# A change to a kernel

A Trainium2 kernel in raw Bass. Each change is traced through the code before it is run; then its result is given, and at the end why.

## The inputs

The reference program's inputs, by name, type and shape:

~~~text
x: float32 [3125, 256]
src: int32 [50000]
dst: int32 [50000]
edge_attr_128: float32 [50000, 128]
edge_attr_16: float32 [50000, 16]
edge_attr_64: float32 [50000, 64]
edge_weight1: float32 [50000, 1]
L0_gnn_W_in2f: float32 [256, 256]
L0_gnn_Wf1: float32 [64, 256]
L0_gnn_bf1: float32 [256]
L0_gnn_Wf2: float32 [256, 256]
L0_gnn_bf2: float32 [256]
L0_gnn_Wo1: float32 [256, 256]
L0_gnn_bo1: float32 [256]
L0_gnn_Wo2: float32 [256, 256]
L0_gnn_bo2: float32 [256]
L0_ffn_router_w: float32 [8, 256]
L0_ffn_w1: float32 [8, 256, 256]
L0_ffn_b1: float32 [8, 256]
L0_ffn_w2: float32 [8, 256, 256]
L0_ffn_b2: float32 [8, 256]
L1_gnn_W_l: float32 [256, 256]
L1_gnn_b_l: float32 [256]
L1_gnn_W_r: float32 [256, 256]
L1_gnn_b_r: float32 [256]
L1_gnn_W_e: float32 [16, 256]
L1_gnn_att: float32 [4, 64]
L1_gnn_W_res: float32 [256, 256]
L1_gnn_bias: float32 [256]
L1_ffn_Wg: float32 [256, 8]
L1_ffn_bg: float32 [8]
L1_ffn_W1: float32 [8, 256, 1024]
L1_ffn_b1: float32 [8, 1024]
L1_ffn_W2: float32 [8, 1024, 256]
L1_ffn_b2: float32 [8, 256]
L2_gnn_W1: float32 [256, 128]
L2_gnn_b1: float32 [128]
L2_gnn_W2: float32 [128, 64]
L2_gnn_b2: float32 [64]
L2_gnn_W3: float32 [64, 128]
L2_gnn_b3: float32 [128]
L2_gnn_W4: float32 [128, 256]
L2_gnn_b4: float32 [256]
L2_ffn_Wr: float32 [256, 8]
L2_ffn_br: float32 [8]
L2_ffn_W1: float32 [8, 256, 256]
L2_ffn_b1: float32 [8, 256]
L2_ffn_g1: float32 [8, 256]
L2_ffn_be1: float32 [8, 256]
L2_ffn_m1: float32 [8, 256]
L2_ffn_v1: float32 [8, 256]
L2_ffn_W2: float32 [8, 256, 256]
L2_ffn_b2: float32 [8, 256]
L2_ffn_g2: float32 [8, 256]
L2_ffn_be2: float32 [8, 256]
L2_ffn_m2: float32 [8, 256]
L2_ffn_v2: float32 [8, 256]
L2_ffn_Wo: float32 [8, 256, 256]
L2_ffn_bo: float32 [8, 256]
L3_gnn_Wn: float32 [256, 256]
L3_gnn_bn: float32 [256]
L3_gnn_We: float32 [256, 128]
L3_gnn_be: float32 [256]
L3_gnn_attn: float32 [1, 1, 256]
L3_ffn_gate_w: float32 [256, 8]
L3_ffn_gate_b: float32 [8]
L3_ffn_w1: float32 [8, 256, 1024]
L3_ffn_b1: float32 [8, 1024]
L3_ffn_w2: float32 [8, 1024, 256]
L3_ffn_b2: float32 [8, 256]
~~~

## The kernel

This version passes the check below. Parts that the changes do not touch are left out, as marked.

~~~python
from contextlib import ExitStack
import numpy as np
import concourse.bass as bass
from concourse import mybir
F32 = mybir.dt.float32
I32 = mybir.dt.int32
BF16 = mybir.dt.bfloat16
FP16 = mybir.dt.float16
U16 = mybir.dt.uint16
ALU = mybir.AluOpType
ACT = mybir.ActivationFunctionType
AX = mybir.AxisListType
P = 128
# ... lines 14 to 23 left out
BATCH = 4
# ... lines 25 to 36 left out
SPAN = 512
SPANS = -(-NP // SPAN)
CELLS = NT * SPANS
KEYS = CELLS + 1
# ... lines 41 to 44 left out
def at(tensor, t, width):
    if isinstance(t, int):
        return tensor[:, t * width:(t + 1) * width]
    return tensor[:, bass.ds(t * width, width)]
# ... lines 49 to 56 left out
        self.number, self.far, self.near = at_column, at_column + 1, at_column + 2
# ... lines 58 to 64 left out
    def __init__(self, eng, sem, base=0):
        self.eng, self.sem, self.base, self.n = eng, sem, base, 0
# ... lines 67 to 80 left out
    def sb(self, name, shape, dt=F32):
        return self.ctx.enter_context(self.nc.sbuf_tensor(f"{self.name}_{name}", shape, dt))
    def ps(self, name, shape, dtype=F32):
        return self.ctx.enter_context(self.nc.psum_tensor(f"{self.name}_{name}", shape, dtype))
    def sem(self, name):
        self.sems.append(self.nc.alloc_semaphore(f"{self.name}_{name}"))
        return self.sems[-1]
class Net:
# ... lines 89 to 94 left out
        self.before = s.sb("before", [P, P])
# ... lines 96 to 98 left out
        self.columns = s.sb("columns", [P, P])
# ... lines 100 to 108 left out
        self.tick = s.sem("tick")
# ... lines 110 to 116 left out
    def table(self, width):
        if width not in self.tables:
            self.tables[width] = self.nc.dram_tensor(f"table{width}", [NP, width], F32, kind="Internal").ap()
# ... lines 120 to 122 left out
def column(vector):
    return vector.rearrange("(p o) -> p o", o=1)
# ... lines 125 to 142 left out
        self.ps = s.ps("turn", [P, 2, 512])
# ... lines 144 to 146 left out
        self.tick = s.sem("tick")
# ... lines 148 to 184 left out
    def turn(self, pe, net, q, k, width=D, tick=None):
# ... lines 186 to 244 left out
class Numbering:
    def __init__(self, s, shared, to, near, far, weight):
        self.to, self.near, self.far, self.weight = to, near, far, weight
# ... lines 248 to 260 left out
        t["part"] = s.sb("part", wide, I32)
# ... lines 262 to 266 left out
        t["ps"] = s.ps("ps_sums", [P, 2, 512])
# ... lines 268 to 273 left out
    def vector(self, dve, net):
        to, near, far = self.to, self.near, self.far
        t = {n: (v if n == "ps" else v[:, :]) for n, v in self.t.items()}
        part, blk, counted = t["part"], t["blk"], self.t["counted"]
# ... lines 278 to 345 left out
class CellNumbering:
    COLUMNS = 13
    GROUPS = EC // COLUMNS
    PARTS = 5
    ROWS = EC // PARTS
    OF_PART = ROWS // COLUMNS
    def __init__(self, s, net, shared, to, near, far, weight):
        self.to, self.near, self.far, self.weight, self.t = to, near, far, weight, shared
# ... lines 354 to 361 left out
        self.before = s.sb("cell_before", [P, P], BF16)
        self.ident = s.sb("cell_ident", [P, P], BF16)
        self.one_column = s.sb("cell_one_column", [P, 2 * self.ROWS - 1], BF16)
        self.all = s.sb("cell_all", [P, P], BF16)
        self.hot_left = s.sb("cell_hot_left", [P, KEYS], BF16)
# ... lines 367 to 373 stand in the diff
        self.upto_high = s.sb("cell_upto_high", [self.ROWS, self.PARTS * CELLS], BF16)
        self.upto_low = s.sb("cell_upto_low", [self.ROWS, self.PARTS * CELLS], BF16)
# ... lines 376 to 387 left out
        self.ps = s.ps("cell_ps", [P, 2, 512])
# ... lines 389 to 391 left out
        self.hot_ready = s.sem("cell_hot_ready")
        self.hot_free = s.sem("cell_hot_free")
        self.part_counted = s.sem("cell_part_counted")
        self.part_kept = s.sem("cell_part_kept")
        self.sums_ready = s.sem("cell_sums_ready")
# ... lines 397 to 402 stand in the diff
    def upto_ps(self, c):
# ... lines 404 to 409 stand in the diff
    def keep_part(self, dve, c):
        dve.wait_ge(self.part_counted, c + 1)
        dve.tensor_copy(at(self.of_column, c, CELLS), self.ps[0:self.ROWS, c % 2, 0:CELLS]).then_inc(self.part_kept, 1)
    def hot_group(self, dve, g, b):
        for c in range(self.COLUMNS):
            ins = dve.tensor_scalar(self.hot[b][:, c * KEYS:(c + 1) * KEYS], self.key_row[:, :],
                                    at(self.key, g * self.COLUMNS + c, 1), None, ALU.is_equal)
        ins.then_inc(self.hot_ready, 1)
    def vector(self, dve, net):
        t, to, near, far = self.t, self.to, self.near, self.far
# ... lines 420 to 436 left out
        dve.tensor_scalar(self.hot_left[:, :], self.key_row[:, :], key[:, EC:EC + 1], None, ALU.is_equal).then_inc(self.hot_ready, 1)
        link(dve.memset(self.ones[:, :], 1.0))
        link(dve.tensor_copy(self.steps[:, :], self.six_i[:, :]))
        for i in range(self.PARTS):
            for n in range(self.OF_PART):
                g = i * self.OF_PART + n
                dve.wait_ge(self.hot_free, g + 1)
# ... lines 444 to 448 left out
        link(dve.tensor_copy(self.count[:, :], t["ps"][:, 1, 0:CELLS]))
# ... lines 450 to 473 left out
        for lo, hi, p in ((0, EC, P), (EC, EC + 1, EX)):
            link(dve.tensor_copy(m[0:p, lo:hi, 0], self.weight[0:p, lo:hi]))
            link(dve.tensor_copy(m[0:p, lo:hi, 1], far[0:p, lo:hi]))
            link(dve.tensor_single_scalar(a_i[0:p, lo:hi], near[0:p, lo:hi], P - 1, op=ALU.bitwise_and))
            link(dve.tensor_copy(m[0:p, lo:hi, 2], a_i[0:p, lo:hi]))
# ... lines 479 to 491 stand in the diff
        put_group(0, 0)
# ... lines 493 to 497 left out
        link(dve.tensor_tensor_reduce(self.picked[0][:, 0:CELLS], self.hot_left[:, 0:CELLS], self.upto_left[:, :], 1.0, 0.0,
# ... lines 499 to 518 left out
    def tensor(self, pe, net):
        pe.sem_inc(self.hot_free, 2)
        pe.sem_inc(self.taken, 2)
        pe.wait_ge(self.lhs_ready, 2)
        for i in range(self.PARTS):
            if i >= 2:
                pe.wait_ge(self.part_kept, i - 1)
            for j in range(self.ROWS):
                n, c = divmod(j, self.COLUMNS)
                if c == 0:
                    pe.wait_ge(self.hot_ready, i * self.OF_PART + n + 2)
                ins = pe.matmul(self.ps[0:self.ROWS, i % 2, 0:CELLS], self.one_column[:, self.ROWS - 1 - j:2 * self.ROWS - 1 - j],
                                self.hot[n % 2][:, c * KEYS:c * KEYS + CELLS], start=j == 0, stop=j == self.ROWS - 1)
                if j == self.ROWS - 1:
                    ins.then_inc(self.part_counted, 1)
                    pe.wait_ge(self.part_counted, i + 1)
                    pe.sem_inc(self.hot_free, 1)
                elif c == self.COLUMNS - 1:
                    ins.then_inc(self.hot_free, 1)
        pe.wait_ge(self.part_kept, self.PARTS)
        part = [at(self.of_column, c, CELLS) for c in range(self.PARTS)]
# ... lines 540 to 546 left out
        for d in range(self.PARTS):
            pe.matmul(self.t["ps"][:, 1, 0:CELLS], self.all[0:self.ROWS, :], part[d], start=d == 0, stop=False)
        pe.matmul(self.t["ps"][:, 1, 0:CELLS], self.all[:, :], self.hot_left[:, 0:CELLS], start=False, stop=True).then_inc(self.sums_ready, 1)
        pe.wait_ge(self.upto_ready, 1)
        for j in range(EC):
            g, c = divmod(j, self.COLUMNS)
# ... lines 553 to 564 stand in the diff
        self.columns = (columns,) * ring if isinstance(columns, int) else columns
        self.placed = placed
        assert len(self.columns) == ring and chunks % ring == 0
        self.rec = [s.sb(f"rec_{to.key}{b}", [P, self.columns[b] * to.width]) for b in range(ring)]
        self.pos_at = [s.sb(f"pos_at_{to.key}{b}", [P, self.columns[b]], I32) for b in range(ring)]
# ... lines 570 to 572 left out
        self.tick = s.sem(f"scatter_tick_{to.key}")
# ... lines 574 to 581 left out
    def taken(self, i, b, width):
        start, n = (i * sum(self.columns) + sum(self.columns[0:b]) + self.first) * width, self.columns[b] * width
        return slice(start, start + n) if isinstance(i, int) else bass.ds(start, n)
    def load(self, sp, q, i, b):
        if not isinstance(i, int) or i:
            sp.wait_ge(self.scattered[b], i * 16 * self.columns[b])
        rec = tiled(self.rec[b][:, :], self.to.width)
        for name, w in self.to.fields:
            c = self.to.first[name]
            rows = self.a[name][0:EC * P, :].rearrange("(p j) w -> p (j w)", p=P)
            sp.dma_start(rec[:, :, c:c + w], tiled(rows[:, self.taken(i, b, w)], w)).then_inc(self.loaded[b], 16)
    def scatter(self, pool, q, i, b):
        to = self.to
        pool.wait_ge(self.loaded[b], (i + 1) * 16 * len(to.fields))
        if self.placed is not None:
            pool.wait_ge(self.placed, q + 1)
        pool.sem_inc(self.tick, 1)
        pool.tensor_copy(tiled(self.rec[b][:, :], to.width)[:, :, to.number:to.width],
                         to.meta[:, self.taken(i, b, META)].rearrange("p (j r) -> p j r", r=META)).then_inc(self.copied, 1)
        pool.tensor_copy(self.pos_at[b][:, :], to.pos[:, self.taken(i, b, 1)]).then_inc(self.copied, 1)
        pool.wait_ge(self.copied, 2 * q + 2)
        pool.sem_inc(self.tick, 1)
# ... lines 604 to 606 left out
    def load_left(self, sp):
        for b in range(self.ring if self.chunks else 0):
            sp.wait_ge(self.scattered[b], self.chunks // self.ring * 16 * self.columns[b])
# ... lines 610 to 619 left out
        to = self.to
# ... lines 621 to 637 left out
        for to in (net.by_src, net.by_dst):
# ... lines 639 to 648 left out
def l0_gnn_nodes(net):
# ... lines 650 to 655 left out
    with ExitStack() as ctx:
# ... lines 657 to 668 left out
        ps = s.ps("ps", [P, 2, 512])
# ... lines 670 to 708 left out
        def _(dve):
# ... lines 710 to 716 left out
            dve.sem_inc(net.tick, 1)
# ... lines 718 to 757 left out
def mark_nodes(eng, net, onehot, near):
    wide = [P, BATCH, P]
    return eng.tensor_tensor(tiled(onehot[:, :], P), net.columns[:, :].unsqueeze(1).to_broadcast(wide),
                             near.unsqueeze(2).to_broadcast(wide), ALU.is_equal)
class Gather:
    def __init__(self, s, net, placed, table, width, lo):
        self.net, self.placed, self.table, self.width, self.lo, self.n = net, placed, table, width, lo, placed.width - lo
        self.rec = [s.sb(f"rec{b}", [P, BATCH * self.n]) for b in range(RING)]
        self.idx = [s.sb(f"idx{b}", [P, BATCH], I32) for b in range(RING)]
# ... lines 767 to 772 stand in the diff
        self.rows_free = s.sem("rows_free")
        self.hot_free = s.sem("hot_free")
        self.pool_tick = s.sem("pool_tick")
        self.pe_tick = s.sem("pe_tick")
    def load_batch(self, sp, q, b):
        sp.wait_ge(self.rec_free, q + 1)
        sp.dma_start(tiled(self.rec[b][:, :], self.n), batch_records(self.placed.records, q, self.lo, self.placed.width))\
            .then_inc(self.rec_loaded[b], 16)
    def load(self, sp, more=None):
        with sp.Fori(0, NB // RING) as i:
            for b in range(RING):
                self.load_batch(sp, i * RING + b, b)
# ... lines 785 to 791 stand in the diff
            pool.indirect_dma_start(at(self.rows[b], k, self.width), None, self.table,
                                    bass.IndirectOffsetOnAxis(self.idx[b][:, k:k + 1], 0)).then_inc(self.rows_loaded[b], 16)
    def gather(self, pool):
        with pool.Fori(0, NB // RING) as i:
            for b in range(RING):
                self.gather_batch(pool, i * RING + b, b)
    def column(self, b, c, k=None):
        c -= self.lo
        if k is None:
            return tiled(self.rec[b][:, :], self.n)[:, :, c]
        return self.rec[b][:, k * self.n + c:k * self.n + c + 1]
# ... lines 803 to 821 stand in the diff
    deepest = max(lag for lag, _ in stages)
    assert deepest <= ring and total % ring == 0
    def alone(t):
        for lag, step in stages:
            q = t - lag
            if 0 <= q < total:
                step(q, q // ring, q % ring)
    for t in range(ring):
        alone(t)
    with eng.Fori(0, total // ring - 1) as j:
        for u in range(ring):
            for lag, step in stages:
                b = (u - lag) % ring
                i = j + 1 if u >= lag else j
                step(i * ring + b, i, b)
    for t in range(total, total + deepest):
        alone(t)
# ... lines 839 to 844 left out
        ins = pe.matmul(ps[:, lo:lo + n], net.zeros[:, 0:P], net.zeros[:, 0:n], start=opens, stop=not opens)
# ... lines 846 to 857 left out
def l0_gnn_edges(net):
# ... lines 859 to 861 left out
    with ExitStack() as ctx:
# ... lines 863 to 922 left out
        def _(dve):
# ... lines 924 to 939 left out
            def hide(q, i, b):
# ... lines 941 to 944 left out
            def message(q, i, b):
# ... lines 946 to 960 left out
            def add(q, i, b):
                for k in range(TWO):
                    n = q * TWO + k
                    dve.wait_ge(summed, n + 1)
                    dve.wait_ge(total_ready, n + TWO)
# ... lines 966 to 972 stand in the diff
            pe.wait_ge(loaded, 80)
            pe.wait_ge(cleared, 4 + HC)
# ... lines 975 to 978 left out
            def turn(q, i, b):
                pe.wait_ge(g.rec_loaded[b], i * 16 + 16)
# ... lines 981 to 985 left out
            def hide(q, i, b):
# ... lines 987 to 1002 left out
            def add(q, i, b):
                for k in range(TWO):
                    n = q * TWO + k
                    pe.wait_ge(msg_ready, n + TWO + 1)
                    pe.wait_ge(total_ready, n + 1)
                    for m in range(2):
                        ins = pe.matmul(ps_s[:, k, 0:D], at(g.onehot[b], 2 * k + m, P), at(msg[b], 2 * k + m, D),
                                        start=m == 0, stop=m == 1)
                    ins.then_inc(summed, 1)
                pe.wait_ge(summed, q * TWO + TWO)
                pe.sem_inc(g.hot_free, 1)
# ... lines 1014 to 1046 left out
def l0_gnn_update(net):
# ... lines 1048 to 1050 left out
    with ExitStack() as ctx:
# ... lines 1052 to 1092 left out
        def _(dve):
# ... lines 1094 to 1106 left out
            def hide(t, i, b):
# ... lines 1108 to 1113 left out
            def add(t, i, b):
                dve.wait_ge(updates, UN + t + 1)
                dve.wait_ge(biased, t + 1)
                dve.tensor_tensor(at(net.x, t, D), at(net.x, t, D), ps_m[:, THIRD[b], 0:D], ALU.add).then_inc(added, 1)
            skewed(dve, (0, take), (3, hide), (5, add), ring=UN, total=NT)
        @block.tensor
        def _(pe):
# ... lines 1121 to 1128 left out
            def hide(t, i, b):
# ... lines 1130 to 1163 left out
def moe(net, name, router, bias, layers, last, last_bias):
    nc, a = net.nc, net.a
    with ExitStack() as ctx:
        s = net.scope(name, ctx)
        xT = s.sb("xT", [P, DC * NP])
        logits = s.sb("logits", [P, NT * EXPERTS])
        mix = s.sb("mix", [P, NT * EXPERTS])
        moe_front(net, name, logits, router, xT=xT)
# ... lines 1172 to 1174 left out
def moe_front(net, name, logits, router, keeps_tokens=False, xT=None, xn=None, beside=None):
    nc, a = net.nc, net.a
    by_expert = router.shape[0] == EXPERTS
    with ExitStack() as ctx:
# ... lines 1179 to 1182 left out
        ps = s.ps("ps", [P, 3, 512])
# ... lines 1184 to 1189 left out
        pool_tick = s.sem("pool_tick")
# ... lines 1191 to 1296 left out
def choose(kind, beside=None):
    def stage(net, name, logits, bias, mix):
        nc = net.nc
        with ExitStack() as ctx:
# ... lines 1301 to 1313 left out
            ps = s.ps("ps", [P, 2, 512])
# ... lines 1315 to 1321 left out
            if to:
# ... lines 1323 to 1325 left out
                groups = s.sb("groups", [P, EXPERTS])
# ... lines 1327 to 1458 left out
def moe_bias(net, name, mix, bias, acc):
    nc = net.nc
    with ExitStack() as ctx:
        s = net.scope(name + "b", ctx)
        rows = s.sb("rows", [EXPERTS, D])
        own = [s.sb(f"own{b}", [P, EXPERTS]) for b in range(UN)]
        ownT = [s.sb(f"ownT{b}", [EXPERTS, P]) for b in range(UN)]
        ps_t = s.ps("ps_t", [EXPERTS, 3, 512])
        ps = s.ps("ps", [P, 3, 512])
        loaded = s.sem("loaded")
        taken = s.sem("taken")
# ... lines 1470 to 1473 left out
        tick = s.sem("tick")
# ... lines 1475 to 1486 left out
            def add(t, i, b):
                dve.wait_ge(biases, UN + t + 1)
                dve.tensor_tensor(at(acc, t, D), at(acc, t, D), ps[:, THIRD[b], 0:D], ALU.add).then_inc(added, 1)
# ... lines 1490 to 1513 left out
def moe_experts(net, name, xT, mix, acc, layers, last):
# ... lines 1515 to 1520 left out
    with ExitStack() as ctx:
# ... lines 1522 to 1529 left out
        own = [[s.sb(f"own{l}_{v}", [P, widths[l + 1]]) for v in range(min(2, len(vs)))]
# ... lines 1531 to 1673 left out
class Counting:
    EACH = 12
    HOTS = 3
    HALF = PAIRS // 2
    def __init__(self, s, net, groups):
        self.net, self.placed, self.groups = net, net.by_src, groups
# ... lines 1680 to 1693 left out
        self.near = s.sb("near", [P, 2 * self.run])
        self.far = s.sb("far", [P, 2 * self.run])
# ... lines 1696 to 1803 left out
    def add(self, dve, ps, g, i, b, u):
        n = g * self.EACH + u
        slot = b * self.EACH + u
        dve.wait_ge(self.item_summed, n + self.HOTS + 1)
        dve.wait_ge(self.total_ready, n + 1)
        dve.wait_ge(self.total_stored[b], 16 * self.EACH * (i + 1))
        dve.scalar_tensor_tensor(self.total[slot][:, :], self.total[slot - 1][:, :], self.keep_now[b][:, u:u + 1], ps, ALU.mult, ALU.add)\
            .then_inc(self.total_ready, 1)
# ... lines 1812 to 1820 left out
        self.choices, self.groups, self.capacity = choices, groups, capacity
# ... lines 1822 to 1827 left out
def moe_sparse(net, name, router, bias, kind, choices, groups, w1, b1, func, w2, b2, keeps_tokens=False, counts=False,
               beside=None):
    with ExitStack() as ctx:
        s = net.scope(name, ctx)
        xn = s.sb("xn", [P, NT * D])
        logits = s.sb("logits", [P, NT * EXPERTS])
        to = Dispatch(net, s, choices, groups, kind == "capacity")
        moe_front(net, name, logits, router, keeps_tokens, xn=xn, beside=beside)
# ... lines 1836 to 1840 left out
def moe_scatter(net, name, xn, to, counting):
    nc = net.nc
    with ExitStack() as ctx:
# ... lines 1844 to 1846 left out
            ps = s.ps("ps", [P, 7, 512])
# ... lines 1848 to 1859 left out
        def _(pool):
# ... lines 1861 to 1863 left out
            pool.sem_inc(net.tick, 1)
# ... lines 1865 to 1871 left out
def moe_groups(net, name, to, w1, b1, func, w2, b2, counting, beside=None):
# ... lines 1873 to 1877 left out
    with ExitStack() as ctx:
# ... lines 1879 to 1901 left out
        hidden = s.sem("hidden")
        active = s.sem("active")
        outs = s.sem("outs")
        y_ready = s.sem("y_ready")
        stored = [s.sem(f"stored{b}") for b in range(2)]
        y_free = s.sem("y_free")
        dve_tick = s.sem("dve_tick")
        act_tick = s.sem("act_tick")
        pe_tick = s.sem("pe_tick")
        pool_tick = s.sem("pool_tick")
        scatter = Scatter(s, net, beside, Beside.GROUP, 2, Beside.GROUPS, first=Beside.of_front, last=False) if beside else None
        assert beside is None or to.groups == Beside.GROUPS
        block = ctx.enter_context(nc.Block())
        run = dict(ring=2, total=to.groups)
        def expert_of(eng, g):
# ... lines 1917 to 1938 left out
        def _(pe):
# ... lines 1940 to 1956 left out
            def hide(g, i, b):
# ... lines 1958 to 2022 left out
        def _(dve):
# ... lines 2024 to 2028 left out
            def keep(g, i, b):
                dve.wait_ge(turned, g + 3)
                dve.wait_ge(hidden, (g + 1) * BANKS)
                dve.tensor_copy(xT[b][:, :], ps_t[:, :]).then_inc(xT_ready, 1)
            def put_out(g, i, b, also):
                e = expert_of(dve, g)
                dve.wait_ge(y_free, g + 1)
                dve.sem_inc(dve_tick, 1)
                for t in range(TILES):
                    also(t)
                    dve.wait_ge(outs, (g + 2) * TILES + t + 1)
# ... lines 2040 to 2065 left out
            skewed(dve, (1, count_first), (0, keep), (1, finish), (2, last), **run)
        @block.gpsimd
        def _(pool):
# ... lines 2069 to 2082 stand in the diff
    with ExitStack() as ctx:
        s = net.scope(name + "o", ctx)
# ... lines 2085 to 2088 left out
        step = s.sem("step")
# ... lines 2090 to 2097 left out
        def _(dve):
            if not to.capacity:
                for t in range(NT):
                    if t % UN == 0:
                        dve.wait_ge(gathered[t // UN], 16 * to.choices * UN)
                    for c in range(to.choices):
                        if c:
                            dve.wait_ge(step, t * (to.choices - 1) + c)
                        ins = dve.scalar_tensor_tensor(at(net.x, t, D), at(rows[c], t, D), to.weight[c][:, t:t + 1], at(net.x, t, D),
                                                       ALU.mult, ALU.add)
                        if c < to.choices - 1:
                            ins.then_inc(step, 1)
# ... lines 2110 to 2143 left out
def edge_means(net):
    nc = net.nc
    placed = net.by_dst
# ... lines 2147 to 2149 left out
    with ExitStack() as ctx:
# ... lines 2151 to 2153 left out
        onehot = [s.sb(f"onehot{b}", [P, BATCH * P]) for b in range(RING)]
# ... lines 2155 to 2160 left out
        ps = s.ps("ps", [P, NT * W])
# ... lines 2162 to 2171 left out
        stored = [s.sem(f"stored{b}") for b in range(RING)]
# ... lines 2173 to 2201 left out
            def add(q, i, b):
                blocks = [block_of(pe, placed, q * TWO + k) for k in range(TWO)]
                pe.wait_ge(onehot_ready, q + 1)
                for k in range(BATCH):
                    ins = pe.matmul(at(ps, blocks[k // 2], W), at(onehot[b], k, P), rec[b][:, k * n:k * n + W],
                                    start=False, stop=False)
                pe.wait_ge(third_ready, q + 1)
                pe.wait_ge(kept, q + 1)
                pe.sem_inc(pe_tick, 1)
                for k in range(BATCH):
                    ins = pe.transpose(at(ps_t[:, b, :], k, P), at(parts[b], k, P), ident[:, :])
                ins.then_inc(turned, 1)
# ... lines 2214 to 2235 left out
        def _(dve):
            link = Chain(dve, chain)
            dve.tensor_copy(ident[:, :], net.ident[:, :]).then_inc(ident_ready, 1)
            def hot(q, i, b):
                dve.wait_ge(loaded[b], i * 16 + 16)
                dve.wait_ge(turned, q + 1)
                mark_nodes(dve, net, onehot[b], tiled(rec[b][:, :], n)[:, :, placed.near - lo]).then_inc(onehot_ready, 1)
# ... lines 2243 to 2261 left out
def gat_edges(net, name, heads, each, table, lo, logits_of, tops=None):
# ... lines 2263 to 2265 left out
    UNITS = -(-heads // 2)
    FLUSH = 1 if tops is None else 2
    placed = net.by_dst
    with ExitStack() as ctx:
# ... lines 2270 to 2306 left out
        logits = logits_of(s, g, ps_x, nodehot, logit, logit_ready, nodehot_ready)
# ... lines 2308 to 2319 left out
        def _(dve):
# ... lines 2321 to 2325 left out
            dve.tensor_scalar(fresh[:, :], placed.keep[:, :], -1.0, HUGE, ALU.add, ALU.mult).then_inc(fresh_step, 1)
# ... lines 2327 to 2330 left out
            dve.wait_ge(cleared, 3 if tops is None else 4)
            dve.wait_ge(fresh_step, 1)
            def tops_of(k, h0):
                def step(q, i, b):
                    n = (q * TWO + k) * UNITS + h0 // 2
                    side = (k * UNITS + h0 // 2) % 2
# ... lines 2337 to 2339 left out
                    for h in range(h0, min(h0 + 2, heads)):
                        c = k * heads + h
                        ins = dve.tensor_tensor_reduce(at(masked, side * 2 + h - h0, PAIR), at(ps_row[:, side, :], h - h0, PAIR),
# ... lines 2343 to 2349 stand in the diff
                dve.wait_ge(top_step, n + 1)
                dve.scalar_tensor_tensor(top_at(b, 0), top_at((b - 1) % RING, TWO - 1), fresh[:, bass.ds(n, 1)],
                                         at(tile_top, 0, heads), ALU.add, ALU.max).then_inc(top_step, 1)
            def raise_second(q, i, b):
                n = q * TWO
                dve.wait_ge(topped, (n + TWO) * UNITS + 2)
# ... lines 2356 to 2363 left out
            def fall(q, i, b):
# ... lines 2365 to 2368 left out
            def add(k):
                def step(q, i, b):
                    n = q * TWO + k
                    if k == 0:
                        dve.wait_ge(shrunk, q + 1)
                    dve.wait_ge(summed, n + TWO + 1)
                    dve.wait_ge(flushed, (n + 1) * FLUSH)
                    dve.wait_ge(total_ready, n + TWO)
                    for h in range(heads):
                        own = slice(h * (each + 1), (h + 1) * (each + 1))
# ... lines 2379 to 2389 stand in the diff
            pe.sem_inc(summed, TWO)
            logits.start_tensor(pe)
            def turn(q, i, b):
                pe.wait_ge(g.hot_ready, q + 1)
                pe.wait_ge(nodehot_ready, q + 1)
                for k in range(BATCH):
                    ins = pe.transpose(at(ps_hot, k, P), at(g.onehot[b], k, P), net.ident[:, :])
                ins.then_inc(hot_turned, 1)
            def turn_logits(k):
                def step(q, i, b):
                    pe.wait_ge(logit_ready, q + 1)
                    for h0 in range(0, heads, 2):
                        n = (q * TWO + k) * UNITS + h0 // 2
                        side = (k * UNITS + h0 // 2) % 2
# ... lines 2404 to 2412 left out
            def add(q, i, b):
                for k in range(TWO):
                    n = q * TWO + k
                    pe.wait_ge(weighted_ready, n + 1)
                    pe.wait_ge(total_ready, n + 1)
                    for m in (2 * k, 2 * k + 1):
                        ins = pe.matmul(ps_s[:, k, 0:W], at(g.onehot[b], m, P), at(weighted, m, W), start=m == 2 * k, stop=m > 2 * k)
                    ins.then_inc(summed, 1)
            def spread(q, i, b):
                pe.wait_ge(shrink_ready, q * TWO + TWO)
                for m in range(BATCH):
                    ins = pe.matmul(at(ps_top, m, heads), at(nodehot[b], m, P), top_at(b, m // 2), start=True, stop=True)
                    if m == 0 and (not isinstance(q, int) or q):
                        ins.then_inc(g.hot_free, 1)
# ... lines 2427 to 2431 left out
        def _(act):
# ... lines 2433 to 2436 left out
            act.wait_ge(cleared, 3 if tops is None else 4)
# ... lines 2438 to 2473 left out
class L1Logits:
    SLOPE = 0.2
    def __init__(self, net, xr, att, s, g, ps_x, nodehot, logit, logit_ready, nodehot_ready):
        self.net, self.xr, self.att, self.g = net, xr, att, g
# ... lines 2478 to 2491 left out
        self.tick = s.sem("e_tick")
        self.pool_tick = s.sem("e_pool_tick")
    def load(self, sp):
        sp.dma_start(self.we[:, :], self.net.a["L1_gnn_W_e"]).then_inc(self.loaded, 16)
        sp.wait_ge(self.split_step, 5)
        for n, (_, part) in enumerate(ATTR_PRODUCTS):
            sp.dma_start(self.we_parts[n * 16:(n + 1) * 16, :], self.we_part[part][:, :]).then_inc(self.parts_laid, 16)
# ... lines 2499 to 2506 stand in the diff
        dve.sem_inc(self.x_read, TWO)
        dve.sem_inc(self.g.rec_free, RING)
# ... lines 2509 to 2521 left out
    def tensor(self, pe, q, i, b):
        pe.wait_ge(self.attr_loaded[b], i * 16 + 16)
        pe.wait_ge(self.nodehot_ready, q + 2)
        pe.sem_inc(self.tick, 1)
        for k in range(TWO):
            n = q * TWO + k
            pe.wait_ge(self.x_read, n + 1)
            for m in range(2):
                out = self.ps_x[:, k, m * D:(m + 1) * D]
                pe.matmul(out, at(self.nodehot[b], 2 * k + m, P), at(self.xr, self.block[k], D), start=True, stop=False)
# ... lines 2532 to 2538 stand in the diff
    def bend(self, dve, q, k):
        e = self.e[k][:, :]
        dve.wait_ge(self.x_read, q * TWO + TWO + k + 1)
        dve.scalar_tensor_tensor(e, e, self.SLOPE, e, ALU.mult, ALU.max).then_inc(self.bent, 1)
    def vector_early(self, dve, q, i, b):
        self.g.wait_rows(dve, i, b)
        self.join(dve, q, b, 0)
    def vector_middle(self, dve, q, i, b):
# ... lines 2547 to 2550 left out
    def multiply(self, pool, q):
        for k in range(TWO):
            e = tiled(self.e[k][:, :], D)
            pool.wait_ge(self.bent, q * TWO + k + 1)
            pool.sem_inc(self.pool_tick, 1)
            pool.tensor_tensor(e, e, self.att[:, :].unsqueeze(1).to_broadcast([P, 2, D]), ALU.mult).then_inc(self.times_att, 1)
    def vector_late(self, dve, q, i, b):
# ... lines 2558 to 2576 left out
def l1_nodes(net, xr, res, att, own_logit):
# ... lines 2578 to 2581 left out
    with ExitStack() as ctx:
# ... lines 2583 to 2591 left out
        ps = s.ps("ps", [P, 3, 2 * 512])
# ... lines 2593 to 2598 left out
        stored = s.sem("stored")
# ... lines 2600 to 2731 left out
def gcn_dense(net, hs):
    nc, a = net.nc, net.a
    WIDE = 10
    HALF = SPAN // 2
# ... lines 2736 to 2746 left out
    with ExitStack() as ctx:
# ... lines 2748 to 2759 left out
        ps = s.ps("ps", [P, 2, 512])
# ... lines 2761 to 2774 left out
        taken = s.sem("taken")
# ... lines 2776 to 2823 left out
        def _(pe):
# ... lines 2825 to 2834 left out
            def project(n):
# ... lines 2836 to 2846 left out
                for j, t in enumerate(tiles(g)):
                    out = ps_p[:, n % 2, column_of(c, g, j):column_of(c, g, j) + n_out]
                    own = slice(0, k_in)
                    if halved(c, g):
                        own = slice(j // 2 * k_in, (j // 2 + 1) * k_in)
# ... lines 2852 to 2884 left out
        def _(dve):
# ... lines 2886 to 2890 left out
            def scale(n):
# ... lines 2892 to 2898 left out
                for h in range(2 if halved(c, g) else 1):
                    own, first = slice(h * k_in, (h + 1) * k_in), g * SPAN + h * HALF
# ... lines 2901 to 2981 left out
        ps = s.ps("ps", [P, 3, 512])
# ... lines 2983 to 3022 left out
class L3Logits:
    SLOPE = 0.01
    def __init__(self, net, wide, s, g, ps_x, nodehot, logit, logit_ready, nodehot_ready):
        self.net, self.wide, self.g, self.logit, self.logit_ready = net, wide, g, logit, logit_ready
        self.prod = s.sb("prod", [P, BATCH * P])
        self.edge = s.sb("edge", [P, BATCH])
        self.step = s.sem("e_step")
        self.tick = s.sem("e_tick")
    def load(self, sp):
        pass
    def load_batch(self, sp, q, b):
# ... lines 3034 to 3039 stand in the diff
        dve.sem_inc(self.g.rec_free, RING)
    def start_tensor(self, pe):
        pass
    def start_scalar(self, act):
        pass
    def blocks(self, pe, q):
        pass
# ... lines 3047 to 3053 stand in the diff
        dve.tensor_tensor(self.edge[:, :], self.edge[:, :], tiled(self.g.rows[b][:, :], D + 1)[:, :, D], ALU.add)\
            .then_inc(self.step, 1)
        dve.sem_inc(self.g.rec_free, 1)
    def vector_late(self, dve, q, i, b):
        dve.wait_ge(self.step, 2 * q + 2)
        dve.scalar_tensor_tensor(self.logit[b][:, :], self.edge[:, :], self.SLOPE, self.edge[:, :], ALU.mult, ALU.max)\
            .then_inc(self.logit_ready, 1)
    def vector_early(self, dve, q, i, b):
        if not isinstance(q, int) or q:
            dve.wait_ge(self.logit_ready, q)
        dve.sem_inc(self.tick, 1)
# ... lines 3065 to 3067 left out
        ins.then_inc(self.step, 1)
# ... lines 3069 to 3075 left out
def l3_nodes(net, wide):
# ... lines 3077 to 3079 left out
    with ExitStack() as ctx:
# ... lines 3081 to 3096 left out
        ps = s.ps("ps", [P, 3, 512])
# ... lines 3098 to 3106 left out
        stored = s.sem("stored")
# ... lines 3108 to 3199 left out
        net = Net(nc, arrays, ctx)
# ... lines 3201 to 3203 left out
def store(net, out):
    nc = net.nc
    with ExitStack() as ctx:
        s = net.scope("store", ctx)
        stored = s.sem("stored")
# ... lines 3209 to 3229 left out
~~~

## The check

Each version is built for the chip and then run in the instruction-level simulator with its race detector on. The run must end, and the outputs must be finite and agree with the reference within bounds. A version can fail by a data race, a semaphore race, a deadlock, NaN or inf, wrong values, a read of memory that it has not written, or a refusal by the build. The simulator fills memory that was never written with NaN and refuses most reads of bytes that still belong to an earlier tile. The race detector takes semaphore waits and drains, with what follows from them, as order. Queue order serves between TensorE's matmuls and transposes, except in the row-tile case below; on another engine it does not order a compute instruction's write after an earlier compute instruction's read, whatever the distance. It also counts as data races, when nothing orders them, two engines on one PSUM bank and 32-partition quadrant, reads included; two matmuls from different row tiles of one tiling mode into one bank and quadrant; and two Pool instructions in which different Q7 cores both read or both write the same 16 partitions, the cores being counted from each operand's start partition. A wait on an engine's compute instruction covers its earlier compute instructions. Most reads of SBUF or PSUM bytes last written under another tensor's name are refused, padding included.

## Change 1, to the kernel above

~~~diff
--- before.py
+++ after.py
@@ -367,7 +367,7 @@
         self.hot = [s.sb(f"cell_hot{b}", [P, self.COLUMNS * KEYS], BF16) for b in range(2)]
         self.posf = [s.sb(f"cell_posf{b}", [P, self.COLUMNS]) for b in range(2)]
         self.posf_left = s.sb("cell_posf_left", [P, 1])
-        self.picked = [s.sb(f"cell_picked{b}", [P, KEYS]) for b in range(2)]
+        self.picked = [s.sb(f"cell_picked{b}", [P, KEYS]) for b in range(4)]
         self.of_column = s.sb("cell_of_column", [self.ROWS, self.PARTS * CELLS], BF16)
         self.upto_column = s.sb("cell_upto_column", [self.ROWS, self.PARTS * CELLS])
         self.upto_i = s.sb("cell_upto_i", [self.ROWS, self.PARTS * CELLS], I32)
@@ -397,6 +397,7 @@
         self.upto_ready = s.sem("cell_upto_ready")
         self.run_ready = s.sem("cell_run_ready")
         self.taken = s.sem("cell_taken")
+        self.odd_taken = s.sem("cell_odd_taken")
         self.meta_ready = s.sem("cell_meta_ready")
         self.pos_ready = s.sem("cell_pos_ready")
         self.tick = s.sem("cell_tick")
@@ -404,6 +405,8 @@
         bank = self.ps if c < 4 else self.t["ps"]
         lo = c % 2 * 256
         return bank[:, c // 2 % 2, lo:lo + CELLS]
+    def run_ps(self, j):
+        return self.ps[:, j // 2 % 2, j % 2 * 256:j % 2 * 256 + CELLS]
     def pool(self, pool):
         pool.iota(self.key_row_i[:, :], pattern=[[1, KEYS]], base=0, channel_multiplier=0).then_inc(self.iotas, 1)
         pool.iota(self.six_i[:, :], pattern=[[SPANS - 1, NT], [1, SPANS]], base=0, channel_multiplier=0).then_inc(self.iotas, 1)
@@ -479,13 +482,19 @@
         dve.sem_inc(self.meta_ready, 1)
         def take_group(g, b):
             for c in range(self.COLUMNS):
-                side = (b * self.COLUMNS + c) % 2
-                dve.wait_ge(self.run_ready, g * self.COLUMNS + c + 1)
-                dve.tensor_tensor_reduce(self.picked[side][:, 0:CELLS], self.hot[b][:, c * KEYS:c * KEYS + CELLS],
-                                         self.ps[:, side, 0:CELLS], 1.0, 0.0, ALU.mult, ALU.add,
-                                         self.posf[b][:, c:c + 1]).then_inc(self.taken, 1)
+                j = g * self.COLUMNS + c
+                if j % 2 == 0:
+                    dve.wait_ge(self.run_ready, j // 2 + 1)
+                ins = dve.tensor_tensor_reduce(self.picked[j % 4][:, 0:CELLS], self.hot[b][:, c * KEYS:c * KEYS + CELLS],
+                                               self.run_ps(j), 1.0, 0.0, ALU.mult, ALU.add, self.posf[b][:, c:c + 1])
+                if j % 2:
+                    ins.then_inc(self.taken, 1)
+                elif c == self.COLUMNS - 1:
+                    ins.then_inc(self.odd_taken, 1)
         def put_group(g, b):
-            dve.wait_ge(self.taken, g * self.COLUMNS + self.COLUMNS + 2)
+            dve.wait_ge(self.taken, (g + 1) * self.COLUMNS // 2 + 2)
+            if (g + 1) * self.COLUMNS % 2:
+                dve.wait_ge(self.odd_taken, g // 2 + 1)
             dve.sem_inc(self.tick, 1)
             dve.tensor_copy(at(to.pos, g, self.COLUMNS), self.posf[b][:, :]).then_inc(self.pos_ready, 1)
         take_group(0, 0)
@@ -553,12 +562,15 @@
             i, row = divmod(j, self.ROWS)
             if c == 0:
                 pe.wait_ge(self.hot_ready, g + self.GROUPS + 2)
-            out = self.ps[:, (g % 2 * self.COLUMNS + c) % 2, 0:CELLS]
+            out = self.run_ps(j)
             own = self.ident[0:self.ROWS, row:row + 1].to_broadcast([self.ROWS, P])
-            pe.wait_ge(self.taken, j + 1)
+            if j % 2 == 0:
+                pe.wait_ge(self.taken, j // 2 + 1)
             pe.matmul(out, self.before[:, :], self.hot[g % 2][:, c * KEYS:c * KEYS + CELLS], start=True, stop=False)
             pe.matmul(out, own, at(self.upto_high, i, CELLS), start=False, stop=False)
-            pe.matmul(out, own, at(self.upto_low, i, CELLS), start=False, stop=True).then_inc(self.run_ready, 1)
+            ins = pe.matmul(out, own, at(self.upto_low, i, CELLS), start=False, stop=True)
+            if j % 2:
+                ins.then_inc(self.run_ready, 1)
 class Scatter:
     def __init__(self, s, net, to, columns, ring, chunks, first=0, last=True, placed=None):
         self.to, self.a, self.ring, self.chunks, self.first = to, net.a, ring, chunks, first
@@ -767,6 +779,7 @@
         self.rows = [s.sb(f"rows{b}", [P, BATCH * width]) for b in range(RING)]
         self.onehot = [s.sb(f"onehot{b}", [P, BATCH * P]) for b in range(RING)]
         self.rec_loaded = [s.sem(f"rec_loaded{b}") for b in range(RING)]
+        self.idx_ready = s.sem("idx_ready")
         self.hot_ready = s.sem("hot_ready")
         self.rows_loaded = [s.sem(f"rows_loaded{b}") for b in range(RING)]
         self.rec_free = s.sem("rec_free")
@@ -785,7 +798,7 @@
                 if more is not None:
                     more(sp, i * RING + b, b)
     def gather_batch(self, pool, q, b):
-        pool.wait_ge(self.hot_ready, q + 1)
+        pool.wait_ge(self.idx_ready, q + 1)
         pool.wait_ge(self.rows_free, q + 1)
         pool.sem_inc(self.pool_tick, 1)
         for k in range(BATCH):
@@ -803,19 +816,21 @@
     def columns(self, b, k, c, w):
         c -= self.lo
         return self.rec[b][:, k * self.n + c:k * self.n + c + w]
-    def hot(self, eng, q, i, b, tick=None):
+    def find(self, eng, q, i, b):
+        eng.wait_ge(self.rec_loaded[b], i * 16 + 16)
+        eng.tensor_copy(self.idx[b][:, :], self.column(b, self.placed.far)).then_inc(self.idx_ready, 1)
+    def hot(self, eng, q, i, b):
+        eng.wait_ge(self.hot_free, q + 1)
+        mark_nodes(eng, self.net, self.onehot[b], self.column(b, self.placed.near)).then_inc(self.hot_ready, 1)
+    def hot_tiles(self, eng, q, i, b, tick):
         eng.wait_ge(self.rec_loaded[b], i * 16 + 16)
         eng.wait_ge(self.hot_free, q + 1)
-        if tick is not None:
-            eng.sem_inc(tick, 1)
-            eng.tensor_copy(self.idx[b][:, :], self.column(b, self.placed.far))
-            for k in range(BATCH):
-                ins = eng.tensor_scalar(at(self.onehot[b], k, P), self.net.columns[:, :], self.column(b, self.placed.near, k),
-                                        None, ALU.is_equal)
-            ins.then_inc(self.hot_ready, 1)
-            return
-        eng.tensor_copy(self.idx[b][:, :], self.column(b, self.placed.far))
-        mark_nodes(eng, self.net, self.onehot[b], self.column(b, self.placed.near)).then_inc(self.hot_ready, 1)
+        eng.sem_inc(tick, 1)
+        eng.tensor_copy(self.idx[b][:, :], self.column(b, self.placed.far)).then_inc(self.idx_ready, 1)
+        for k in range(BATCH):
+            ins = eng.tensor_scalar(at(self.onehot[b], k, P), self.net.columns[:, :], self.column(b, self.placed.near, k),
+                                    None, ALU.is_equal)
+        ins.then_inc(self.hot_ready, 1)
     def wait_rows(self, eng, i, b):
         eng.wait_ge(self.rows_loaded[b], i * 16 * BATCH + 16 * BATCH)
 def skewed(eng, *stages, ring=RING, total=NB):
@@ -966,7 +981,8 @@
                     dve.wait_ge(flushed, n + 1)
                     dve.scalar_tensor_tensor(total[k][:, :], total[1 - k][:, :], g.placed.keep[:, bass.ds(n, 1)],
                                              ps_s[:, k, 0:D], ALU.mult, ALU.add).then_inc(total_ready, 1)
-            skewed(dve, (0, lambda q, i, b: g.hot(dve, q, i, b)), (2, message), (1, hide), (3, add))
+            skewed(dve, (0, lambda q, i, b: g.find(dve, q, i, b)), (1, lambda q, i, b: g.hot(dve, q, i, b)),
+                   (3, message), (2, hide), (4, add))
         @block.tensor
         def _(pe):
             pe.sem_inc(g.hot_free, RING)
@@ -2069,14 +2085,17 @@
             def store(g, i, b):
                 if beside:
                     scatter.scatter(pool, g, i, b)
+                if not isinstance(g, int) or g:
+                    pool.wait_ge(stored[1 - b], (i + b) * 16)
+                    pool.sem_inc(y_free, 1)
                 pool.wait_ge(y_ready, (g + 2) * TILES)
                 pool.sem_inc(pool_tick, 1)
                 pool.dma_start(to.outputs[bass.ds(g * SLICE, SLICE), :].rearrange("(t p) d -> p t d", p=P),
                                tiled(y[b][:, :], D)).then_inc(stored[b], 16)
-                pool.wait_ge(stored[b], i * 16 + 16)
-                pool.sem_inc(y_free, 1)
             pool.sem_inc(y_free, 2)
             skewed(pool, (0, store), **run)
+            for b in range(2):
+                pool.wait_ge(stored[b], 16 * (to.groups // 2))
 def moe_combine(net, name, to):
     nc = net.nc
     LARGEST = float(np.finfo(np.float32).max)
@@ -2343,7 +2362,7 @@
                                                        at(outside[b], k, PAIR), 1.0, -HUGE, ALU.add, ALU.max,
                                                        tile_top[:, c:c + 1])
                     ins.then_inc(topped, 1)
-                return 3, step
+                return 4, step
             def raise_first(q, i, b):
                 n = q * TWO
                 dve.wait_ge(topped, (n + 1) * UNITS + 2)
@@ -2379,11 +2398,12 @@
                         ins = dve.scalar_tensor_tensor(total[k][:, own], total[1 - k][:, own], shrink[b][:, k * heads + h:k * heads + h + 1],
                                                        ps_s[:, k, own], ALU.mult, ALU.add)
                     ins.then_inc(total_ready, 1)
-                return 4, step
+                return 5, step
             units = [tops_of(k, h0) for k in range(TWO) for h0 in range(0, heads, 2)]
-            early, middle, late, hot = ((2, lambda q, i, b, part=part: part(dve, q, i, b)) for part in logits.vector_steps())
-            ends = ((3, fall), add(0), late, add(1)) if UNITS > 1 else (late, (0, hot[1]), (3, fall), add(0), add(1))
-            skewed(dve, *units[:UNITS + 1], (3, raise_first), *units[UNITS + 1:], early, (3, raise_second), middle, *ends)
+            early, middle, late, find, hot = ((lag, lambda q, i, b, part=part: part(dve, q, i, b)) for lag, part in
+                                              zip((3, 3, 3, 0, 1), logits.vector_steps()))
+            ends = ((4, fall), add(0), late, add(1)) if UNITS > 1 else (late, hot, (4, fall), add(0), add(1))
+            skewed(dve, find, *units[:UNITS + 1], (4, raise_first), *units[UNITS + 1:], early, (4, raise_second), middle, *ends)
         @block.tensor
         def _(pe):
             pe.sem_inc(g.hot_free, RING)
@@ -2499,8 +2519,10 @@
     def load_batch(self, sp, q, b):
         sp.dma_start(self.attrT[b][:, :], self.net.attr_parts[bass.ds(q * P, P), :]).then_inc(self.attr_loaded[b], 16)
     def gather(self, pool):
-        skewed(pool, (0, lambda q, i, b: self.g.hot(pool, q, i, b, self.pool_tick)), (0, lambda q, i, b: self.g.gather_batch(pool, q, b)),
+        skewed(pool, (0, lambda q, i, b: self.g.hot_tiles(pool, q, i, b, self.pool_tick)), (0, lambda q, i, b: self.g.gather_batch(pool, q, b)),
                (2, lambda q, i, b: self.multiply(pool, q)))
+    def find(self, dve, q, i, b):
+        pass
     def hot(self, dve, q, i, b):
         pass
     def start_vector(self, dve):
@@ -2532,7 +2554,7 @@
                 ins = pe.matmul(out, at(self.attrT[b], 2 * k + m, P), self.we_parts[:, :], start=False, stop=True)
             ins.then_inc(self.sums, 1)
     def vector_steps(self):
-        return self.vector_early, self.vector_middle, self.vector_late, self.hot
+        return self.vector_early, self.vector_middle, self.vector_late, self.find, self.hot
     def join(self, dve, q, b, k):
         dve.wait_ge(self.sums, q * TWO + k + 1)
         dve.tensor_tensor(self.e[k][:, :], self.ps_x[:, k, 0:2 * D], at(self.g.rows[b], k, 2 * D), ALU.add).then_inc(self.x_read, 1)
@@ -3034,6 +3056,8 @@
         pass
     def gather(self, pool):
         self.g.gather(pool)
+    def find(self, dve, q, i, b):
+        self.g.find(dve, q, i, b)
     def hot(self, dve, q, i, b):
         self.g.hot(dve, q, i, b)
     def start_vector(self, dve):
@@ -3047,7 +3071,7 @@
     def tensor(self, pe, q, i, b):
         pass
     def vector_steps(self):
-        return self.vector_early, self.vector_middle, self.vector_late, self.hot
+        return self.vector_early, self.vector_middle, self.vector_late, self.find, self.hot
     def vector_middle(self, dve, q, i, b):
         self.g.wait_rows(dve, i, b)
         dve.wait_ge(self.step, 2 * q + 1)
~~~

### Trace

1. Hunks in order.
 - `picked` grows from 2 to 4 tiles of `[P, KEYS]`. A semaphore `odd_taken` is added.
 - `run_ps(j)` is added: bank `j//2%2`, half `j%2*256`.
 - `take_group`/`put_group` count `run_ready` and `taken` per pair of columns; `odd_taken` covers an odd tail.
 - The PE loop waits `taken` at even j and increments `run_ready` at odd j.
 - Gather: `idx_ready` is added, `gather_batch` waits on it, and `hot` splits into `find`, `hot` and `hot_tiles`.
 - l0 edges: `find` at lag 0, the other stages one later.
 - `store` in `moe_groups`: the wait on `stored` and the `y_free` increment move to the next trip, with a final wait.
 - gat edges: lags 3→4, 4→5, 2→3, with `find` first. L1Logits and L3Logits get `find`.

2. PSUM slots of the pairs. j=0: bank 0, columns 0..; j=1: bank 0, columns 256..; j=2 and 3: bank 1; j=4: bank 0. Does the `start=True` of j=1 destroy j=0? The Trainium skill's PSUM page says that `first_mm` clears has_written bits over the bank, not data. Column 0's three matmuls are finished by then, since the PE issues j=0 whole before j=1 and matmuls complete in order. The sum of j=0 stays. `upto_ps` already puts `CELLS` columns at offset 256, so the halves fit.

3. Reuse of a bank. `pe.sem_inc(self.taken, 2)`; at j=0 the wait is 1, at j=2 it is 2, at j=4 it is 3. The third unit comes from DVE's j=1 instruction, which also covers j=0 before it. PE therefore writes bank 0 only after both reads. At j=26 the wait is 14, meaning 12 pairs taken, through j=23; bank 13%2=1 was last read by pair 11, j=22 and 23. DVE reads pair p only after `run_ready` p+1, given at the odd column. No bank is shared at one time.

4. `picked[j % 4]`: j=4 writes tile 0, last written at j=0. DVE's wait `run_ready` 3 follows PE's wait on `taken` 3, so j=0 and j=1 are complete. j=5 has no wait of its own, but the one before j=4 covers tile 1. At j=13, tile 1 was last used at j=9; the wait at j=12 for 7 follows PE's `taken` 7, meaning pairs 0 to 4, so j=9 is included. The growth is 2·KEYS·4 bytes, small.

5. `put_group`. g=0: `13//2 + 2` = 8, six pairs, through j=11; `13 % 2` is 1, so `odd_taken` 1 covers j=12. g=1: 26//2+2 = 15, pair 12, j=25. g=2: 39//2+2 = 21, j≤37, and `odd_taken` 2 for j=38. All of `posf` is ordered. Rewriting `posf[b]` at g+2 follows `put_group(g+1)`, whose wait is on instructions issued after the copy of g.

6. Tail and look-ahead. At j=12 DVE waits for pair 6, which needs PE's j=13, which waits `hot_ready` for group 1. Is hot group 1 issued before `take_group(0, 0)`? The lines that build the second-pass hots (450-473 and 493-497) are left out, so this stays open. If it were issued after, the kernel would hang. Likewise, an odd EC would leave the last even column without an increment; EC is left out. EC is 65·OF_PART, so an even OF_PART is needed. Whether `g` is always a Python int, as `self.picked[j % 4]` requires, also rests on 493-497; the printed call `take_group(0, 0)` is an int.

7. Hots in the new order. DVE's read of `hot[1]` at j=13 has no wait directly before it. The wait at j=12 on pair 6 follows PE's wait on `hot_ready` for group 1, so that hot is written. PE's reads of group g's hot end before DVE passes the last wait of that group, so a later overwrite is ordered.

8. `find` without `hot_free`. It writes `idx[b]`; the earlier gather of q-RING may still be reading it? It waits `rec_loaded[b]`, whose load waits `rec_free` q+1. In L3, `vector_middle` gives `rec_free` after `wait_rows`, so the gather of q-RING has landed. For l0 the `rec_free` line is left out; message(q-RING), at trip q-RING+3, comes before find(q) in DVE order whenever RING is at least 4, and it depends on the gathered rows if the unseen lines read as the stage names say.

9. `hot` lost its `rec_loaded` wait. `find(q)` on the same engine, one trip earlier, makes that wait first. `gather_batch` reads only `idx`, and `idx_ready` sits on the copy. In L1, Pool's `hot_tiles` keeps both waits and increments `idx_ready` on its copy; Pool then waits q+1 for it before the DMA.

10. Lags. In l0 and gat every VectorE stage but `find` moved by one, so all old relations among these stages hold, the stage order in a trip included. `assert deepest <= ring` now needs RING ≥ 5 in gat. RING is left out. In the passing code hot(q) at trip q waited on `hot_free` q+1, met by spread(q-RING+1), which waits `shrink_ready`. If that follows `fall`, at trip q-RING+4 and after hot in its trip, RING was already at least 5.

11. `store`. g=0: skipped, an int 0. g=1 (i=0, b=1): waits `stored[0]` ≥ 16. g=2 (i=1, b=0): `stored[1]` ≥ 16. g=3: `stored[0]` ≥ 32. These are the DMA of g-1 each time. `put_out(g)` needs `y_free` g+1 from base 2, so g-1 increments, that is the one in store(g-1), after the DMA of g-2: the last user of `y[b]`. That increment precedes store(g-1)'s wait on `y_ready`, so no cycle forms. The last trip leaves one DMA outstanding, and the closing waits `16 * (to.groups // 2)` cover both.

12. Weighing. No printed line gives a failure. The remaining exposures are hidden constants and look-ahead: a hang at j=12 or at an odd EC, or a build stop on `assert deepest <= ring`. The riskiest new access is `find`'s write of `idx[b]`, closed in L3 by the `rec_loaded` wait through `rec_free`. The forecast is a pass, with a hang as the next candidate.

Verdict before the run: it passes the check (chance of passing: 73 in 100).

### Result

The version passed the check. It also gave the right result on a Trainium2 chip.

## Why change 1 passed

A near version failed with a data race:

~~~text
RaceCondition: Single-core race (core 0)
WRITE(l0n_cell_picked0) without proper synchronization with prior op WRITE(l0n_cell_picked0) which is DVE instruction #484, but this WRITE is only synchronized with DVE instructions through #483.
Prior Instruction I-945 : DVE TENSOR_TENSOR_REDUCE wait:S[l0n_cell_run_ready]>=1 out=[dt.float32@l0n_cell_picked0_set:[[176, 128], [1, 175]], dt.float32@l0n_cell_posf0_set:[[13, 128], [1, 1]]] in=[dt.bfloat16@l0n_cell_hot0_set:[[2288, 128], [1, 175]], dt.float32@l0n_cell_ps_set:[[1024, 128], [1, 175]], 0, 1] isa_opcode=174 verify=True op_name=TENSOR_TENSOR_REDUCE rd1_en=True subdim=0 shape=CustomDveShape.TTSS imm2=0.0 row=1 perf_max=0 stateful=False 
[cut]
~~~

From that version to this one (the hunks that bear on the fault; 3 others are left out):

~~~diff
--- before.py
+++ after.py
@@ -368,5 +368,5 @@
         self.posf = [s.sb(f"cell_posf{b}", [P, self.COLUMNS]) for b in range(2)]
         self.posf_left = s.sb("cell_posf_left", [P, 1])
-        self.picked = [s.sb(f"cell_picked{b}", [P, KEYS]) for b in range(2)]
+        self.picked = [s.sb(f"cell_picked{b}", [P, KEYS]) for b in range(4)]
         self.of_column = s.sb("cell_of_column", [self.ROWS, self.PARTS * CELLS], BF16)
         self.upto_column = s.sb("cell_upto_column", [self.ROWS, self.PARTS * CELLS])
@@ -486,5 +486,5 @@
                 if j % 2 == 0:
                     dve.wait_ge(self.run_ready, j // 2 + 1)
-                ins = dve.tensor_tensor_reduce(self.picked[j % 2][:, 0:CELLS], self.hot[b][:, c * KEYS:c * KEYS + CELLS],
+                ins = dve.tensor_tensor_reduce(self.picked[j % 4][:, 0:CELLS], self.hot[b][:, c * KEYS:c * KEYS + CELLS],
                                                self.run_ps(j), 1.0, 0.0, ALU.mult, ALU.add, self.posf[b][:, c:c + 1])
                 if j % 2:
~~~

The place most easily broken is the scratch output `self.picked`, rewritten on the Vector engine, where under the stated check a write needs a wait or an explicit drain that covers the earlier write. `take_group` now waits once per pair.

With four tiles, j=4 returns to tile 0, last written at j=0. Before it DVE waits `run_ready` for 3. PE gives that third unit after `pe.wait_ge(self.taken, j // 2 + 1)` with j=4, a wait for 3. `taken` starts at 2, so the third unit is DVE's own j=1 instruction, which covers j=0. The line that keeps this right is `self.picked[j % 4]` with `range(4)`.

The near version had `self.picked[j % 2]`. There j=2 rewrites tile 0 after a wait for `run_ready` 2. PE's j=2 waits for `taken` 2, which `pe.sem_inc(self.taken, 2)` already meets, so nothing orders j=2 after j=0. The message shows this: a write of `l0n_cell_picked0` against I-945, which waits `l0n_cell_run_ready` >= 1 and is DVE #484, synchronized only through #483. I-945 is likely j=0 and the unnamed second write likely j=2. Two PSUM banks let PE run one pair ahead of DVE, so DVE's wait for a pair proves complete only the pairs up to two before it, which the scratch must allow. The deciding rule comes from the check and the message.

The trace in hindsight. The forecast was right. Step 4 decided it: the `taken` 3 behind `run_ready` 3 covers j=0 and j=1, and at j=13 the wait for 7 covers five pairs, through j=9. 

Step 12 names the write of `idx[b]` as the riskiest access, while the near run broke on `picked`, which step 4 had closed.

Steps 6, 8 and 10 rest in part on left-out lines, and so does step 5 for the order of later groups. The pass settles step 6's doubts about `hot_ready` look-ahead, the parity of EC and an integer `g`. It also settles step 10's doubt about the assert on RING, and step 8's about the l0 write of `idx[b]` for this check.

To carry over. When waits are thinned from each item to each pair, recount every rotating buffer, write-only scratch included: where neither a drain nor TensorE's own queue order serves, the wait before a compute instruction's reuse must need the completion of the previous write and of any reads of it, and units given in advance do not show it.
